# First full version of the GNN residual-layernorm kernel: windowed one-hot gather, per-group deduplication, four scatter-add tables, dense epilogue

A Trainium2 kernel in raw Bass, reviewed for correctness before it was run.

## The reference

~~~python
import numpy as np
import jax
import jax.numpy as jnp
def _softmax(x, axis=-1):
    return jax.nn.softmax(x, axis=axis)
def _gelu(x):
    return jax.nn.gelu(x, approximate=True)
def _silu(x):
    return jax.nn.silu(x)
def _sigmoid(x):
    return jax.nn.sigmoid(x)
def _layernorm(x, axis=-1, eps=1e-05):
    m = jnp.mean(x, axis=axis, keepdims=True)
    v = jnp.var(x, axis=axis, keepdims=True)
    return (x - m) / jnp.sqrt(v + eps)
def _scatter_add(tgt, idx, src, axis=0):
    return tgt.at[idx].add(src)
def _segment_sum(src, seg, n):
    return jax.ops.segment_sum(src, seg, n)
kernel_name = 'mk_gnn_resnorm_d1_gnn_r8_2c994b'
def setup_inputs(seed: int=0):
    np.random.seed(seed)
    _w = jnp.asarray
    def _rec_inputs():
        import jax
        import jax.numpy as jnp
        _gk = jax.random.key(seed)
        x = -0.0005121 + 1.001 * jax.random.normal(jax.random.fold_in(_gk, 1), (6250, 64), jnp.float32)
        _s = jax.random.randint(jax.random.fold_in(_gk, 2), (100000,), 0, 6250, jnp.int32)
        _d = jax.random.randint(jax.random.fold_in(_gk, 3), (100000,), 0, 6250, jnp.int32)
        _loop = jnp.arange(6250, dtype=jnp.int32)
        src = jnp.concatenate([_s, _d, _loop])
        dst = jnp.concatenate([_d, _s, _loop])
        _o = jnp.argsort(dst, stable=True)
        src = src[_o]
        dst = dst[_o]
        edge_attr_64 = 0.000189758 + 1.00013 * jax.random.normal(jax.random.fold_in(_gk, 12), (206250, 64), jnp.float32)
        return (x, src, dst, edge_attr_64)
    x, src, dst, edge_attr_64 = _rec_inputs()
    def _L0_gnn_setup():
        import jax, jax.numpy as jnp
        import numpy as np
        N_NODES = 6250
        N_EDGES = 100000
        IN_NODE = 64
        IN_EDGE = 64
        HIDDEN = 128
        OUT_NODE = 64
        def _linear_params(key, fan_in, fan_out):
            k1, k2 = jax.random.split(key)
            bound = 1.0 / np.sqrt(fan_in)
            W = jax.random.uniform(k1, (fan_out, fan_in), jnp.float32, -bound, bound)
            b = jax.random.uniform(k2, (fan_out,), jnp.float32, -bound, bound)
            return (W, b)
        key = jax.random.key(seed)
        ks = jax.random.split(key, 10)
        src_node_features = jax.random.normal(ks[0], (N_NODES, IN_NODE), jnp.float32)
        edge_index = jax.random.randint(ks[1], (2, N_EDGES), 0, N_NODES, dtype=jnp.int32).astype(jnp.int64)
        edge_attr = jax.random.normal(ks[2], (N_EDGES, IN_EDGE), jnp.float32)
        u = jax.random.normal(ks[3], (1, 16), jnp.float32)
        batch = jnp.zeros((N_NODES,), jnp.int64)
        W1a, b1a = _linear_params(ks[4], IN_NODE + IN_EDGE, HIDDEN)
        W1b, b1b = _linear_params(ks[5], HIDDEN, OUT_NODE)
        W2a, b2a = _linear_params(ks[6], IN_NODE + OUT_NODE, HIDDEN)
        W2b, b2b = _linear_params(ks[7], HIDDEN, OUT_NODE)
        Wr, br = _linear_params(ks[8], OUT_NODE + IN_NODE, OUT_NODE)
        return {'src_node_features': src_node_features, 'edge_index': edge_index, 'edge_attr': edge_attr, 'u': u, 'batch': batch, 'W1a': W1a, 'b1a': b1a, 'W1b': W1b, 'b1b': b1b, 'W2a': W2a, 'b2a': b2a, 'W2b': W2b, 'b2b': b2b, 'Wr': Wr, 'br': br}
    _L0_gnn_all = _L0_gnn_setup()
    _L0_gnn_in = {k: v for k, v in _L0_gnn_all.items() if k in ('u', 'W1a', 'b1a', 'W1b', 'b1b', 'W2a', 'b2a', 'W2b', 'b2b', 'Wr', 'br')}
    del _L0_gnn_all
    return {'x': x, 'src': src, 'dst': dst, 'edge_attr_64': edge_attr_64, 'L0_gnn_u': _L0_gnn_in['u'], 'L0_gnn_W1a': _L0_gnn_in['W1a'], 'L0_gnn_b1a': _L0_gnn_in['b1a'], 'L0_gnn_W1b': _L0_gnn_in['W1b'], 'L0_gnn_b1b': _L0_gnn_in['b1b'], 'L0_gnn_W2a': _L0_gnn_in['W2a'], 'L0_gnn_b2a': _L0_gnn_in['b2a'], 'L0_gnn_W2b': _L0_gnn_in['W2b'], 'L0_gnn_b2b': _L0_gnn_in['b2b'], 'L0_gnn_Wr': _L0_gnn_in['Wr'], 'L0_gnn_br': _L0_gnn_in['br']}
def reference(x, src, dst, edge_attr_64, L0_gnn_u, L0_gnn_W1a, L0_gnn_b1a, L0_gnn_W1b, L0_gnn_b1b, L0_gnn_W2a, L0_gnn_b2a, L0_gnn_W2b, L0_gnn_b2b, L0_gnn_Wr, L0_gnn_br):
    import jax
    import jax.numpy as jnp
    def _L0_gnn_ref(src_node_features, edge_index, edge_attr, u, batch, W1a, b1a, W1b, b1b, W2a, b2a, W2b, b2b, Wr, br):
        import jax, jax.numpy as jnp
        import numpy as np
        N_NODES = 6250
        N_EDGES = 100000
        IN_NODE = 64
        IN_EDGE = 64
        HIDDEN = 128
        OUT_NODE = 64
        def _linear_params(key, fan_in, fan_out):
            k1, k2 = jax.random.split(key)
            bound = 1.0 / np.sqrt(fan_in)
            W = jax.random.uniform(k1, (fan_out, fan_in), jnp.float32, -bound, bound)
            b = jax.random.uniform(k2, (fan_out,), jnp.float32, -bound, bound)
            return (W, b)
        n_nodes = src_node_features.shape[0]
        row, col = (edge_index[0], edge_index[1])
        msg = jnp.concatenate([src_node_features[col], edge_attr], axis=1)
        h = jax.nn.relu(msg @ W1a.T + b1a)
        h = h @ W1b.T + b1b
        sums = jax.ops.segment_sum(h, row, num_segments=n_nodes)
        counts = jax.ops.segment_sum(jnp.ones((h.shape[0],), h.dtype), row, num_segments=n_nodes)
        agg = sums / jnp.maximum(counts, 1.0)[:, None]
        z = jnp.concatenate([src_node_features, agg], axis=1)
        z = jax.nn.relu(z @ W2a.T + b2a)
        z = z @ W2b.T + b2b
        out = jnp.concatenate([z, src_node_features], axis=1) @ Wr.T + br
        return out
    edge_index = jnp.stack([src, dst])
    batch0 = jnp.zeros((6250,), jnp.int32)
    x = _layernorm(x + _L0_gnn_ref(x, edge_index, edge_attr_64, L0_gnn_u, batch0, L0_gnn_W1a, L0_gnn_b1a, L0_gnn_W1b, L0_gnn_b1b, L0_gnn_W2a, L0_gnn_b2a, L0_gnn_W2b, L0_gnn_b2b, L0_gnn_Wr, L0_gnn_br), axis=-1)
    return x
_drawn_inputs = setup_inputs
def setup_inputs(seed=0):
    import zlib
    import numpy as np
    out = dict(_drawn_inputs(seed))
    spreads = {}
    factors = {'edge_attr_64': 8.0,
     'L0_gnn_W1a': 8.0,
     'L0_gnn_b1a': 30.821,
     'L0_gnn_W1b': 8.0,
     'L0_gnn_b1b': 58.172,
     'L0_gnn_b2a': 28.271,
     'L0_gnn_b2b': 11.011,
     'L0_gnn_br': 4.291}
    for name, (base, spread) in spreads.items():
        noise = np.random.default_rng([zlib.crc32(name.encode()), seed]).standard_normal(out[name].shape)
        drawn = base * np.exp(spread * noise) if base else spread * noise
        out[name] = jnp.asarray(drawn.astype(out[name].dtype))
    for name, factor in factors.items():
        out[name] = (out[name] * factor).astype(out[name].dtype)
    return out
~~~

## The kernel

A first version; none has passed the check yet.

The kernel projects the node features once into `ptab`. It uses the sorted `dst` to gather each 512-edge group through a 128-row window and a one-hot matmul, and a runtime loop repeats this if any group spans more rows. Edges of one lane column that share a source are summed by an equality matmul, and one representative row is scatter-added into one of four DRAM tables. An epilogue merges the tables, forms the mean, runs the node MLP with the residual folded into `Wr`, and normalises each row.

~~~python
import numpy as np
import concourse.bass as bass
from concourse import mybir
from contextlib import ExitStack
N = 6250
E = 206250
D = 64
H = 128
NA = 50
NP_ROWS = 128 * NA
GE = 512
NG = 403
NC = 101
CE = 2048
TAIL = E - (NC - 1) * CE
R = 4
TW = 65
MW = 66
EPS = 1e-5
W_X, W_E, W_1B, W_2X, W_2A, W_2B, W_RZ, W_RX, W_EB, W_B1A, W_B2A, W_B2B, W_ALL = (
    0, 128, 256, 320, 448, 576, 640, 704, 768, 833, 834, 835, 836)
C_IOTA, C_THR, C_TRASH, C_POW, C_ONE, C_EPS, C_ID, C_LANE, C_ALL = 0, 1, 2, 3, 4, 5, 8, 136, 648
def program(nc, x, src, dst, ea, wpk, cst, out):
    f32, bf16, i32 = mybir.dt.float32, mybir.dt.bfloat16, mybir.dt.int32
    ALU, ACT, AX = mybir.AluOpType, mybir.ActivationFunctionType, mybir.AxisListType
    ptab = nc.dram_tensor("ptab", [NP_ROWS, H], f32, kind="Internal").ap()
    tabs = [nc.dram_tensor(f"tab{r}", [NP_ROWS, TW], f32, kind="Internal").ap() for r in range(R)]
    srcp = nc.dram_tensor("srcp", [NC, CE], f32, kind="Internal").ap()
    rows = nc.dram_tensor("rows", [2, NC, CE], bf16, kind="Internal").ap()
    rowk = nc.dram_tensor("rowk", [1, NC, CE], bf16, kind="Internal").ap()
    ctx = ExitStack()
    with ctx:
        def sb(name, shape, dt=f32):
            return ctx.enter_context(nc.sbuf_tensor(name, shape, dt))
        def pb(name, shape):
            return ctx.enter_context(nc.psum_tensor(name, shape, f32))
        def sem(name):
            return ctx.enter_context(nc.semaphore(name))
        W = sb("W", [128, W_ALL])
        C = sb("C", [128, C_ALL])
        ident = C[:, C_ID:C_ID + 128]
        xT = sb("xT", [65, NP_ROWS])
        df = sb("df", [NC, CE])
        st = sb("st", [NC, CE])
        base = sb("base", [NC, 4])
        wb = sb("wb", [NC, 4], i32)
        mx = sb("mx", [NC, 4])
        span = sb("span", [NC, 1])
        spm = sb("spm", [1, 4])
        spi = sb("spi", [1, 4], i32)
        onesb = sb("onesb", [2, 128], bf16)
        SC = sb("SC", [128, 21056])
        xs = SC[:, 0:NA * D]
        psb = SC[:, 3200:3200 + NA * H]
        zt = SC[:, 9600:9600 + NA * TW]
        di = SC[0:NC, 12864:12864 + CE].bitcast(i32)
        si = SC[0:NC, 14912:14912 + CE].bitcast(i32)
        d2 = SC[0:NC, 16960:16960 + CE]
        sf = SC[0:NC, 19008:19008 + CE]
        kf = SC[0:NC, 0:CE]
        ge0 = SC[0:NC, 2048:2048 + CE]
        inw = SC[0:NC, 4096:4096 + CE]
        sp0 = SC[0:NC, 6144:6144 + CE]
        sp = SC[0:NC, 8192:8192 + CE]
        spn = SC[0:NC, 10240:10240 + CE].bitcast(i32)
        hii = SC[0:NC, 12288:12288 + CE].bitcast(i32)
        keyb = SC[0:NC, 14336:14336 + CE // 2].bitcast(bf16)
        hib = SC[0:NC, 15360:15360 + CE // 2].bitcast(bf16)
        lob = SC[0:NC, 16384:16384 + CE // 2].bitcast(bf16)
        T = [SC[:, r * NA * TW:(r + 1) * NA * TW] for r in range(R)]
        Y = SC[:, 13000:13000 + NA * D]
        Q = SC[:, 16200:16200 + NA * D]
        NB = 3
        rS = sb("rS", [2, NB, CE], bf16)
        rK = sb("rK", [1, NB, CE], bf16)
        scol = sb("scol", [128, NB, 16])
        eab = sb("eab", [128, NB, 4, 4 * D])
        win = sb("win", [128, 4, H])
        eaT = sb("eaT", [128, 2, 2, 128])
        oh = sb("oh", [128, 2, GE])
        eq = sb("eq", [128, 4, 4, 128])
        hT = sb("hT", [128, 2, GE])
        mt = sb("mt", [128, 2, 4, MW])
        ot = sb("ot", [128, 4, 4, TW])
        t1 = sb("t1", [128, 2, 4])
        ix = sb("ix", [128, 4, 4], i32)
        psT = pb("psT", [128, 512])
        psK = pb("psK", [128, 512])
        psS = pb("psS", [128, 512])
        psH = pb("psH", [128, 512])
        psM = pb("psM", [128, 512])
        psO = pb("psO", [128, 512])
        psX = pb("psX", [128, 512])
        def col(c, p=128):
            return C[0:p, c:c + 1]
        p_ms, p_x, p_w, p_i, p_c, p_tx, p_cx, p_pp, p_cp, p_z, p_pt, p_sp, p_st, p_np = [
            sem(f"p{i}") for i in range(14)]
        with nc.Block() as block:
            @block.sync
            def _(e):
                e.dma_start(C[:, :], cst).then_inc(p_c, 16)
                e.dma_start(W[:, :], wpk).then_inc(p_w, 16)
                e.wait_ge(p_ms, 1)
                e.dma_start(xs[0:125, :], x.rearrange("(p a) f -> p (a f)", a=NA)).then_inc(p_x, 16)
                e.wait_ge(p_ms, 4)
                for r in range(R):
                    e.dma_start(tabs[r].rearrange("(p a) f -> p (a f)", a=NA), zt).then_inc(p_z, 16)
                e.wait_ge(p_cp, 13)
                e.dma_start(ptab.rearrange("(p a) f -> p (a f)", a=NA), psb).then_inc(p_pt, 16)
                e.wait_ge(p_z, 16 * R)
                e.wait_ge(p_pt, 16)
            @block.scalar
            def _(e):
                e.wait_ge(p_ms, 3)
                for t, s in ((di, dst), (si, src)):
                    e.dma_start(t[0:NC - 1, :], s[0:(NC - 1) * CE].rearrange("(p n) -> p n", n=CE)).then_inc(p_i, 16)
                    e.dma_start(t[NC - 1:NC, 0:TAIL], s[(NC - 1) * CE:E].rearrange("(p n) -> p n", p=1)).then_inc(p_i, 16)
                for b in range(13):
                    n = min(4, NA - 4 * b)
                    e.wait_ge(p_pp, b + 1)
                    ps = (psH, psM)[b % 2]
                    e.activation(psb[:, 4 * b * H:(4 * b + n) * H], ps[:, 0:n * H], ACT.Copy).then_inc(p_cp, 1)
            @block.vector
            def _(e):
                e.memset(xs, 0.0).then_inc(p_ms, 1)
                e.memset(di, 30000).then_inc(p_ms, 1)
                e.memset(si, 0).then_inc(p_ms, 1)
                e.memset(zt, 0.0).then_inc(p_ms, 1)
                e.memset(onesb[:, :], 1.0)
                e.memset(xT[64:65, :], 1.0)
                e.wait_ge(p_c, 16)
                for s in range(2):
                    for j in range(4):
                        e.tensor_copy(mt[:, s, j, 64:65], col(C_ONE))
                        e.tensor_copy(mt[:, s, j, 65:66], col(C_POW))
                for b in range(13):
                    n = min(4, NA - 4 * b)
                    e.wait_ge(p_tx, b + 1)
                    ps = (psT, psK)[b % 2]
                    e.tensor_copy(xT[0:64, 4 * b * 128:(4 * b + n) * 128], ps[0:64, 0:n * 128]).then_inc(p_cx, 1)
                e.wait_ge(p_i, 64)
                e.tensor_copy(df[:, :], di).then_inc(p_st, 1)
                e.tensor_copy(sf, si).then_inc(p_st, 1)
                e.wait_ge(p_st, 2)
                e.tensor_scalar(d2, df[:, :], 20000.0, None, ALU.is_lt).then_inc(p_st, 1)
                e.tensor_tensor(st[:, :].rearrange("p (g n) -> p g n", g=4), sf.rearrange("p (g n) -> p g n", g=4),
                                C[0:NC, None, C_LANE:C_LANE + GE].to_broadcast([NC, 4, GE]), ALU.subtract)
                e.tensor_reduce(base[:, :], df[:, :].rearrange("p (g n) -> p g n", g=4), AX.X, ALU.min).then_inc(p_st, 1)
                e.wait_ge(p_st, 4)
                e.tensor_tensor(sf, d2, df[:, :], ALU.mult).then_inc(p_st, 1)
                e.wait_ge(p_st, 5)
                e.tensor_reduce(mx[:, :], sf.rearrange("p (g n) -> p g n", g=4), AX.X, ALU.max).then_inc(p_st, 1)
                e.wait_ge(p_st, 6)
                e.tensor_tensor(mx[:, :], mx[:, :], base[:, :], ALU.subtract).then_inc(p_st, 1)
                e.wait_ge(p_st, 7)
                e.tensor_reduce(span[:, :], mx[:, :], AX.X, ALU.max).then_inc(p_sp, 1)
                e.wait_ge(p_np, 1)
                e.tensor_reduce(spm[0:1, 0:1], psX[0:1, 0:NC], AX.X, ALU.max).then_inc(p_st, 1)
                e.wait_ge(p_st, 8)
                e.tensor_scalar(spi[0:1, 0:1], spm[0:1, 0:1], 0.0, None, ALU.max).then_inc(p_st, 1)
                e.wait_ge(p_st, 9)
                e.tensor_scalar(spi[0:1, 1:2], spi[0:1, 0:1], 0x7F80, None, ALU.bitwise_and).then_inc(p_st, 1)
                e.wait_ge(p_st, 10)
                e.tensor_scalar(spi[0:1, 2:3], spi[0:1, 1:2], 1.0 / 128, 1.0, ALU.mult, ALU.add).then_inc(p_st, 1)
            @block.tensor
            def _(e):
                e.wait_ge(p_c, 16)
                e.wait_ge(p_x, 16)
                e.wait_ge(p_w, 16)
                def xpose(b):
                    n = min(4, NA - 4 * b)
                    if b >= 2:
                        e.wait_ge(p_cx, b - 1)
                    ps = (psT, psK)[b % 2]
                    for i in range(n):
                        a = 4 * b + i
                        last = e.transpose(ps[0:64, i * 128:(i + 1) * 128], xs[:, a * D:(a + 1) * D], ident)
                    last.then_inc(p_tx, 1)
                def project(b):
                    n = min(4, NA - 4 * b)
                    e.wait_ge(p_cx, b + 1)
                    if b >= 2:
                        e.wait_ge(p_cp, b - 1)
                    ps = (psH, psM)[b % 2]
                    for i in range(n):
                        a = 4 * b + i
                        last = e.matmul(ps[:, i * H:(i + 1) * H], xT[0:64, a * 128:(a + 1) * 128],
                                        W[0:64, W_X:W_X + H], start=True, stop=True)
                    last.then_inc(p_pp, 1)
                xpose(0)
                for b in range(13):
                    if b + 1 < 13:
                        xpose(b + 1)
                    project(b)
                e.wait_ge(p_sp, 1)
                e.matmul(psX[0:1, 0:NC], span[:, :], ident[0:NC, 0:NC], start=True, stop=True).then_inc(p_np, 1)
        npass = nc.values_load(spi[0:1, 2:3], min_val=1, max_val=50,
                               skip_runtime_bounds_check_because="a span under 6250, over 128, plus 1")
        q_k, q_b, q_v, q_d = [sem(f"q{i}") for i in range(4)]
        s_ch = [sem(f"s_ch{i}") for i in range(NB)]
        s_win = [sem(f"s_win{i}") for i in range(4)]
        s_T, s_K, s_S, s_h, s_M, s_O = [sem(f"s_{c}") for c in "TKShMO"]
        s_eat, s_oh, s_eq, s_relu, s_m, s_t1, s_out = [sem(f"s_v{i}") for i in range(7)]
        s_sc = [sem(f"s_sc{r}") for r in range(R)]
        again = [q_k, q_b, q_v, q_d, *s_ch, *s_win, s_T, s_K, s_S, s_h, s_M, s_O,
                 s_eat, s_oh, s_eq, s_relu, s_m, s_t1, s_out, *s_sc]
        with nc.Fori(0, npass) as _k:
            with nc.Block() as block:
                @block.vector
                def _(e):
                    g4 = "p (g n) -> p g n"
                    turn = [0]
                    def then(ins):
                        turn[0] += 1
                        ins.then_inc(q_v, 1)
                        e.wait_ge(q_v, turn[0])
                    e.tensor_scalar(wb[:, :], base[:, :], float(N - 1), None, ALU.min)
                    then(e.tensor_tensor(kf.rearrange(g4, g=4), df[:, :].rearrange(g4, g=4),
                                         base[:, :, None].to_broadcast([NC, 4, GE]), ALU.subtract))
                    e.tensor_copy(keyb.rearrange("c (g j p) -> c g j p", g=4, j=4),
                                  kf.rearrange("c (g p j) -> c g j p", g=4, j=4)).then_inc(q_k, 1)
                    then(e.tensor_scalar(ge0, kf, 0.0, None, ALU.is_ge))
                    then(e.scalar_tensor_tensor(inw, kf, 127.0, ge0, ALU.is_le, ALU.mult))
                    then(e.tensor_tensor(sp0, st[:, :], inw, ALU.mult))
                    then(e.tensor_tensor(sp.rearrange(g4, g=4), sp0.rearrange(g4, g=4),
                                         C[0:NC, None, C_LANE:C_LANE + GE].to_broadcast([NC, 4, GE]), ALU.add))
                    then(e.tensor_copy(spn, sp))
                    then(e.tensor_scalar(hii, spn, 0x7FC0, None, ALU.bitwise_and))
                    e.tensor_copy(hib.rearrange("c (g j p) -> c g j p", g=4, j=4),
                                  hii.rearrange("c (g p j) -> c g j p", g=4, j=4)).then_inc(q_k, 1)
                    e.tensor_tensor(lob.rearrange("c (g j p) -> c g j p", g=4, j=4),
                                    sp.rearrange("c (g p j) -> c g j p", g=4, j=4),
                                    hii.rearrange("c (g p j) -> c g j p", g=4, j=4), ALU.subtract).then_inc(q_k, 1)
                    e.tensor_scalar(base[:, :], base[:, :], 128.0, None, ALU.add)
                @block.sync
                def _(e):
                    e.wait_ge(q_k, 1)
                    e.dma_start(rowk[0], keyb).then_inc(q_d, 16)
                    e.wait_ge(q_v, 5)
                    e.dma_start(srcp, sp).then_inc(q_d, 16)
                    e.wait_ge(q_k, 2)
                    e.dma_start(rows[0], hib).then_inc(q_d, 16)
                    e.wait_ge(q_k, 3)
                    e.dma_start(rows[1], lob).then_inc(q_d, 16)
                    e.wait_ge(q_d, 64)
            with nc.Block() as block:
                def arrived(e, g):
                    c = g // 4
                    e.wait_ge(s_ch[c % NB], chunk_sem(c))
                def chunk_sem(c):
                    k = 16 * 4 * (c // NB + 1)
                    return k + 32 if c == NC - 1 else k
                @block.sync
                def _(e):
                    for c in range(NC):
                        s = c % NB
                        if c >= NB:
                            e.wait_ge(s_out, 4 * (c - NB) + 4)
                        e.dma_start(rS[:, s, :], rows[:, c, :]).then_inc(s_ch[s], 16)
                        e.dma_start(rK[:, s, :], rowk[:, c, :]).then_inc(s_ch[s], 16)
                        e.dma_start(scol[:, s, :].rearrange("p (g j) -> p g j", g=4),
                                    srcp[c].rearrange("(g p j) -> p g j", g=4, j=4)).then_inc(s_ch[s], 16)
                        ev = ea[c * CE:min(E, (c + 1) * CE), :]
                        if c < NC - 1:
                            e.dma_start(eab[:, s, :, :],
                                        ev.rearrange("(g p j) f -> p g (j f)", g=4, j=4)).then_inc(s_ch[s], 16)
                        else:
                            e.dma_start(eab[:, s, 0:2, :],
                                        ev[0:1024].rearrange("(g p j) f -> p g (j f)", g=2, j=4)).then_inc(s_ch[s], 16)
                            e.dma_start(eab[0:106, s, 2, :],
                                        ev[1024:1448].rearrange("(p j) f -> p (j f)", j=4)).then_inc(s_ch[s], 16)
                            e.dma_start(eab[106:107, s, 2, 0:2 * D],
                                        ev[1448:1450].rearrange("(p j) f -> p (j f)", j=2)).then_inc(s_ch[s], 16)
                        for i in range(4):
                            g = 4 * c + i
                            if g >= NG:
                                break
                            w = e.value_load(wb[c:c + 1, i:i + 1], min_val=0, max_val=N - 1)
                            if g >= 4:
                                e.wait_ge(s_h, g - 3)
                            e.dma_start(win[:, i, :], ptab[bass.ds(w, 128), :]).then_inc(s_win[i], 16)
                @block.tensor
                def _(e):
                    def stage1(g):
                        s, i = (g // 4) % NB, g % 4
                        arrived(e, g)
                        if g >= 1:
                            e.wait_ge(s_eat, g)
                        for q in range(2):
                            last = e.transpose(psT[:, q * 128:(q + 1) * 128],
                                               eab[:, s, i, q * 128:(q + 1) * 128], ident)
                        last.then_inc(s_T, 1)
                        if g >= 1:
                            e.wait_ge(s_oh, g)
                        e.matmul(psK[:, :], onesb[0:1, :], rK[0:1, s, i * GE:(i + 1) * GE],
                                 start=True, stop=True).then_inc(s_K, 1)
                        if g >= 1:
                            e.wait_ge(s_eq, g)
                        e.matmul(psS[:, :], onesb[:, :], rS[:, s, i * GE:(i + 1) * GE],
                                 start=True, stop=True).then_inc(s_S, 1)
                    def stage2(g):
                        e.wait_ge(s_win[g % 4], 16 * (g // 4 + 1))
                        e.wait_ge(s_oh, g + 1)
                        e.wait_ge(s_eat, g + 1)
                        if g >= 1:
                            e.wait_ge(s_relu, g)
                        e.matmul(psH[:, :], win[:, g % 4, :], oh[:, g % 2, :], start=True, stop=False)
                        for h in range(2):
                            p = 64 * h
                            o = psH[:, :].rearrange("p (q h e) -> p h q e", q=2, h=2)[:, h]
                            last = e.matmul(o, W[p:p + 64, W_E:W_E + H], eaT[p:p + 64, g % 2, :, :],
                                            start=False, stop=(h == 1))
                        last.then_inc(s_h, 1)
                    def stage3(g):
                        e.wait_ge(s_relu, g + 1)
                        if g >= 1:
                            e.wait_ge(s_m, g)
                        for j in range(4):
                            last = e.matmul(psM[:, j * D:(j + 1) * D], hT[:, g % 2, j * 128:(j + 1) * 128],
                                            W[:, W_1B:W_1B + D], start=True, stop=True)
                        last.then_inc(s_M, 1)
                    def stage4(g):
                        e.wait_ge(s_m, g + 1)
                        e.wait_ge(s_eq, g + 1)
                        if g >= 1:
                            e.wait_ge(s_out, g)
                        for j in range(4):
                            last = e.matmul(psO[:, j * MW:(j + 1) * MW], eq[:, g % 4, j, :], mt[:, g % 2, j, :],
                                            start=True, stop=True)
                        last.then_inc(s_O, 1)
                    for i in range(NG + 3):
                        if i < NG:
                            stage1(i)
                        if 0 <= i - 1 < NG:
                            stage2(i - 1)
                        if 0 <= i - 2 < NG:
                            stage3(i - 2)
                        if 0 <= i - 3 < NG:
                            stage4(i - 3)
                @block.scalar
                def _(e):
                    def copy_ea(g):
                        e.wait_ge(s_T, g + 1)
                        if g >= 2:
                            e.wait_ge(s_h, g - 1)
                        e.activation(eaT[:, g % 2, :, :], psT[:, 0:256].rearrange("p (q e) -> p q e", q=2),
                                     ACT.Copy).then_inc(s_eat, 1)
                    def relu(g):
                        e.wait_ge(s_h, g + 1)
                        if g >= 2:
                            e.wait_ge(s_M, g - 1)
                        e.activation(hT[:, g % 2, :], psH[:, :], ACT.Relu,
                                     bias=W[:, W_B1A:W_B1A + 1]).then_inc(s_relu, 1)
                    def copy_m(g):
                        e.wait_ge(s_M, g + 1)
                        if g >= 2:
                            e.wait_ge(s_O, g - 1)
                        e.activation(mt[:, g % 2, :, 0:D], psM[:, 0:4 * D].rearrange("p (j f) -> p j f", j=4),
                                     ACT.Copy).then_inc(s_m, 1)
                    for i in range(NG + 2):
                        if i < NG:
                            copy_ea(i)
                        if 0 <= i - 1 < NG:
                            relu(i - 1)
                        if 0 <= i - 2 < NG:
                            copy_m(i - 2)
                @block.vector
                def _(e):
                    def onehot(g):
                        e.wait_ge(s_K, g + 1)
                        if g >= 2:
                            e.wait_ge(s_h, g - 1)
                        e.tensor_scalar(oh[:, g % 2, :], psK[:, :], col(C_IOTA), None, ALU.is_equal).then_inc(s_oh, 1)
                    def same(g):
                        s, i = (g // 4) % NB, g % 4
                        arrived(e, g)
                        e.wait_ge(s_S, g + 1)
                        if g >= 4:
                            e.wait_ge(s_O, g - 3)
                        e.tensor_tensor(eq[:, g % 4, :, :], psS[:, :].rearrange("p (j e) -> p j e", j=4),
                                        scol[:, s, 4 * i:4 * i + 4, None].to_broadcast([128, 4, 128]),
                                        ALU.is_equal).then_inc(s_eq, 1)
                    def finish(g):
                        s, i = (g // 4) % NB, g % 4
                        e.wait_ge(s_O, g + 1)
                        if g >= 4:
                            for r in range(R):
                                e.wait_ge(s_sc[r], 16 * (g - 3))
                        po = psO[:, 0:4 * MW].rearrange("p (j f) -> p j f", j=4)
                        e.tensor_scalar(t1[:, g % 2, :], po[:, :, 65], col(C_THR), col(C_TRASH),
                                        ALU.is_gt, ALU.mult).then_inc(s_t1, 1)
                        e.tensor_copy(ot[:, g % 4, :, :], po[:, :, 0:TW]).then_inc(s_t1, 1)
                        e.wait_ge(s_t1, 2 * g + 2)
                        e.tensor_tensor(ix[:, g % 4, :], t1[:, g % 2, :], scol[:, s, 4 * i:4 * i + 4],
                                        ALU.max).then_inc(s_out, 1)
                    for i in range(NG + 3):
                        if i < NG:
                            onehot(i)
                            same(i)
                        if 0 <= i - 3 < NG:
                            finish(i - 3)
                @block.gpsimd
                def _(e):
                    for g in range(NG):
                        e.wait_ge(s_out, g + 1)
                        for j in range(4):
                            if g >= 1:
                                e.wait_ge(s_sc[j], 16 * g)
                            e.indirect_dma_start(tabs[j], bass.IndirectOffsetOnAxis(ap=ix[:, g % 4, j:j + 1], axis=0),
                                                 ot[:, g % 4, j, :], None, compute_op=ALU.add).then_inc(s_sc[j], 16)
                    for j in range(R):
                        e.wait_ge(s_sc[j], 16 * NG)
            for s in again:
                nc.sync.sem_clear(s)
            nc.all_engine_barrier()
        aggT = oh[0:65, :, :]
        z1T = hT
        z2T = eq[0:64, 0:2, :, :].rearrange("p s j e -> p s (j e)")
        cnt = sb("cnt", [128, 4, NA])
        e_l = [sem(f"e_l{r}") for r in range(R)]
        e_v, e_w, e_ta, e_ca, e_z1, e_r1, e_z2, e_c2, e_y, e_cy, e_n, e_q, e_o = [sem(f"e{i}") for i in range(13)]
        with nc.Block() as block:
            def width(b):
                return min(4, NA - 4 * b)
            def y_copy(e, b):
                n = width(b)
                e.wait_ge(e_y, b + 1)
                e.tensor_copy(Y[:, 4 * b * D:(4 * b + n) * D], psO[:, 0:n * D]).then_inc(e_cy, 1)
            @block.sync
            def _(e):
                for r in range(R):
                    e.dma_start(T[r], tabs[r].rearrange("(p a) f -> p (a f)", a=NA)).then_inc(e_l[r], 16)
                e.wait_ge(e_n, 8)
                e.dma_start(out.rearrange("(p a) f -> p (a f)", a=NA), Q[0:125, :]).then_inc(e_o, 16)
                e.wait_ge(e_o, 16)
            @block.vector
            def _(e):
                turn = [0]
                def then(ins):
                    turn[0] += 1
                    ins.then_inc(e_v, 1)
                    e.wait_ge(e_v, turn[0])
                then(e.tensor_tensor(W[0:64, W_RX:W_RX + D], W[0:64, W_RX:W_RX + D], ident[0:64, 0:64], ALU.add))
                e.wait_ge(e_l[0], 16)
                for r in range(1, R):
                    e.wait_ge(e_l[r], 16)
                    then(e.tensor_tensor(T[0], T[0], T[r], ALU.add))
                Tv = T[0].rearrange("p (a f) -> p a f", f=TW)
                then(e.tensor_scalar(cnt[:, 0, :], Tv[:, :, 64], 1.0, None, ALU.max))
                then(e.reciprocal(cnt[:, 1, :], cnt[:, 0, :]))
                then(e.tensor_tensor(Tv[:, :, 0:64], Tv[:, :, 0:64],
                                     cnt[:, 1, :, None].to_broadcast([128, NA, 64]), ALU.mult))
                then(e.tensor_scalar(Tv[:, :, 64], Tv[:, :, 64], 1.0, None, ALU.min))
                e.sem_inc(e_w, 1)
                for b in range(13):
                    n = width(b)
                    e.wait_ge(e_ta, b + 1)
                    if b >= 2:
                        e.wait_ge(e_z1, b - 1)
                    e.tensor_copy(aggT[:, b % 2, 0:n * 128], (psT, psK)[b % 2][0:65, 0:n * 128]).then_inc(e_ca, 1)
                    if b >= 1:
                        y_copy(e, b - 1)
                y_copy(e, 12)
                Yv = Y.rearrange("p (a f) -> p a f", f=D)
                Qv = Q.rearrange("p (a f) -> p a f", f=D)
                def norm(ins, k):
                    ins.then_inc(e_n, 1)
                    e.wait_ge(e_n, k)
                e.wait_ge(e_cy, 13)
                norm(e.tensor_reduce(cnt[:, 0, :], Yv, AX.X, ALU.add), 1)
                norm(e.tensor_scalar(cnt[:, 1, :], cnt[:, 0, :], 1.0 / D, None, ALU.mult), 2)
                norm(e.tensor_tensor(Yv, Yv, cnt[:, 1, :, None].to_broadcast([128, NA, D]), ALU.subtract), 3)
                norm(e.tensor_tensor(Q, Y, Y, ALU.mult), 4)
                norm(e.tensor_reduce(cnt[:, 2, :], Qv, AX.X, ALU.add), 5)
                e.wait_ge(e_q, 1)
                norm(e.reciprocal(cnt[:, 0, :], cnt[:, 3, :]), 6)
                norm(e.tensor_copy(cnt[:, 1, :], cnt[:, 0, :]), 7)
                norm(e.tensor_tensor(Qv, Yv, cnt[:, 1, :, None].to_broadcast([128, NA, D]), ALU.mult), 8)
            @block.scalar
            def _(e):
                e.wait_ge(e_w, 2)
                e.activation(W[64:65, W_2A:W_2A + H], psX[64:65, 0:H], ACT.Copy).then_inc(e_w, 1)
                for b in range(13):
                    n = width(b)
                    e.wait_ge(e_z1, b + 1)
                    if b >= 2:
                        e.wait_ge(e_z2, b - 1)
                    e.activation(z1T[:, b % 2, 0:n * 128], (psS, psH)[b % 2][:, 0:n * 128], ACT.Relu,
                                 bias=W[:, W_B2A:W_B2A + 1]).then_inc(e_r1, 1)
                    e.wait_ge(e_z2, b + 1)
                    if b >= 2:
                        e.wait_ge(e_y, b - 1)
                    e.activation(z2T[:, b % 2, 0:n * 128], psM[0:64, 0:n * 128], ACT.Identity,
                                 bias=W[0:64, W_B2B:W_B2B + 1]).then_inc(e_c2, 1)
                e.wait_ge(e_n, 5)
                e.activation(cnt[:, 3, :], cnt[:, 2, :], ACT.Sqrt, bias=col(C_EPS), scale=1.0 / D).then_inc(e_q, 1)
            @block.tensor
            def _(e):
                Tv = T[0].rearrange("p (a f) -> p a f", f=TW)
                e.wait_ge(e_w, 1)
                e.matmul(psX[0:65, 0:H], W[0:64, W_EB:W_EB + 65], W[0:64, W_2A:W_2A + H],
                         start=True, stop=True).then_inc(e_w, 1)
                def xpose(b):
                    if b >= 2:
                        e.wait_ge(e_ca, b - 1)
                    for i in range(width(b)):
                        last = e.transpose((psT, psK)[b % 2][0:65, i * 128:(i + 1) * 128], Tv[:, 4 * b + i, :], ident)
                    last.then_inc(e_ta, 1)
                def first(b):
                    n = width(b) * 128
                    e.wait_ge(e_ca, b + 1)
                    if b >= 2:
                        e.wait_ge(e_r1, b - 1)
                    ps = (psS, psH)[b % 2][:, 0:n]
                    e.matmul(ps, W[0:64, W_2X:W_2X + H], xT[0:64, 4 * b * 128:4 * b * 128 + n], start=True, stop=False)
                    e.matmul(ps, W[0:65, W_2A:W_2A + H], aggT[:, b % 2, 0:n], start=False, stop=True).then_inc(e_z1, 1)
                def second(b):
                    n = width(b) * 128
                    e.wait_ge(e_r1, b + 1)
                    if b >= 1:
                        e.wait_ge(e_c2, b)
                    e.matmul(psM[0:64, 0:n], W[:, W_2B:W_2B + D], z1T[:, b % 2, 0:n],
                             start=True, stop=True).then_inc(e_z2, 1)
                def third(b):
                    e.wait_ge(e_c2, b + 1)
                    if b >= 1:
                        e.wait_ge(e_cy, b)
                    for i in range(width(b)):
                        a = 4 * b + i
                        e.matmul(psO[:, i * D:(i + 1) * D], z2T[:, b % 2, i * 128:(i + 1) * 128],
                                 W[0:64, W_RZ:W_RZ + D], start=True, stop=False)
                        last = e.matmul(psO[:, i * D:(i + 1) * D], xT[:, a * 128:(a + 1) * 128],
                                        W[0:65, W_RX:W_RX + D], start=False, stop=True)
                    last.then_inc(e_y, 1)
                e.wait_ge(e_w, 3)
                xpose(0)
                for b in range(13):
                    if b + 1 < 13:
                        xpose(b + 1)
                    first(b)
                    second(b)
                    third(b)
def constants():
    p = np.arange(128)
    c = np.zeros((128, C_ALL), np.float32)
    c[:, C_IOTA] = p
    c[:, C_THR] = 1.25 * 2.0 ** (p + 1 - 64)
    c[:, C_TRASH] = N + p
    c[:, C_POW] = 2.0 ** (p - 64)
    c[:, C_ONE] = 1.0
    c[:, C_EPS] = EPS
    c[:, C_ID:C_ID + 128] = np.eye(128)
    c[:, C_LANE:C_LANE + GE] = N + np.arange(GE) // 4
    return c
def kernel(**inputs):
    import concourse.bacc as bacc
    from concourse.bass_utils import run_bass_kernel_spmd
    a = {k.replace("L0_gnn_", ""): np.ascontiguousarray(v) for k, v in inputs.items()}
    w = np.zeros((128, W_ALL), np.float32)
    w[0:64, W_X:W_X + H] = a["W1a"][:, 0:64].T
    w[0:64, W_E:W_E + H] = a["W1a"][:, 64:128].T
    w[64:128, W_E:W_E + H] = a["W1a"][:, 64:128].T
    w[:, W_1B:W_1B + D] = a["W1b"].T
    w[0:64, W_2X:W_2X + H] = a["W2a"][:, 0:64].T
    w[0:64, W_2A:W_2A + H] = a["W2a"][:, 64:128].T
    w[:, W_2B:W_2B + D] = a["W2b"].T
    w[0:64, W_RZ:W_RZ + D] = a["Wr"][:, 0:64].T
    w[0:64, W_RX:W_RX + D] = a["Wr"][:, 64:128].T
    w[64, W_RX:W_RX + D] = a["br"]
    w[0:64, W_EB:W_EB + 64] = np.eye(64)
    w[0:64, W_EB + 64] = a["b1b"]
    w[:, W_B1A] = a["b1a"]
    w[:, W_B2A] = a["b2a"]
    w[0:64, W_B2B] = a["b2b"]
    arrays = {"in_x": a["x"], "in_src": a["src"], "in_dst": a["dst"], "in_ea": a["edge_attr_64"],
              "in_w": w, "in_c": constants()}
    nc = bacc.Bacc("TRN2", target_bir_lowering=False, num_devices=1)
    args = [nc.dram_tensor(n, v.shape, mybir.dt.from_np(v.dtype), kind="ExternalInput").ap()
            for n, v in arrays.items()]
    out = nc.dram_tensor("out_y", (N, D), mybir.dt.float32, kind="ExternalOutput").ap()
    program(nc, *args, out)
    r = run_bass_kernel_spmd(nc, [arrays], core_ids=[0])
    return r.results[0]["out_y"]
~~~

## The check

The check is the build for the chip, then a run in the instruction-level simulator with its race detector on. The run must end, and the outputs must be finite and agree with the reference within bounds. The ways it can end:

A. it passes
B. a data race: two accesses to the same memory (SBUF, PSUM or DRAM) that nothing orders, a PSUM bank conflict among them
C. a semaphore race: a wait that different increments can meet, or an increment or clear that is not ordered with a wait and can change what the wait sees
D. deadlock or hang: instructions wait on each other for ever, whether the build finds the cycle, the simulator stops, or the run times out
E. NaN or inf turns up in an output or on the way
F. wrong values: finite, but they differ from the reference by more than the check allows
G. a read of memory that was never written or still holds another tile's data, or an access out of bounds
H. the build refuses the kernel: no space, an operand or instruction that the hardware rules do not allow, or a check of the builder such as low-precision accumulation
I. the chip stops the program with an error

## The review, before the run

**Index algebra.** Edge lane = 4p+j everywhere. `eab` uses `(g p j) f -> p g (j f)`, the key and source rows are written as `c g j p`, and `psH` columns are j·128+p with j = 2q+h. `same` compares `psS` with `scol[p, 4i+j]`, so the layouts agree. Keys 0..127 are exact in bf16, and no larger key rounds into that range. Sources split into multiples of 64 plus 0..63, both exact.

**Deduplication.** The power column sums 2^(p-64). The highest lane of a duplicate set sees at most 2·2^(p-64), and any other sees at least 3·2^(p-64). The threshold is 2.5·2^(p-64), so exactly one lane survives. The rest go to N+p ≤ 6377 < 6400, so indices within one scatter are unique. This matters because the Trainium skill's DMA page says a repeated row loses addends.

**Tail.** 1450 = 1024 + 424 + 2. Pad lanes have key 30000-base, match no window row and go to trash. Stale `eab` lanes hold finite data from chunk 97.

**Trip count.** Mean in-degree is 33, so a 512-edge group spans about 16 rows and `npass` is 1. The `p_st` counts run 1..11 and match their waits.

**`s_ch`.** Four DMAs give 64 per chunk. Chunk 100 is the 34th on slot 1 and gives 33·64+96 = 2208 = 2176+32. Reuse waits on `s_out` ≥ 4(c-3)+4, which follows every reader of that slot.

**Slot reuse.**
- `win`: `s_h` ≥ g-3 means group g-4 was consumed.
- `oh` and `eaT`: `s_h` ≥ g-1.
- `hT`: `s_M` ≥ g-1.
- `mt`: `s_O` ≥ g-1.
- `eq`: `s_O` ≥ g-3.
- `ot` and `ix`: every `s_sc[r]` ≥ 16(g-3).
- `s_out` rides on `ix`, issued after the wait on `s_t1` ≥ 2g+2, so `ot` is complete too.

**Scatter.** `e.wait_ge(s_sc[j], 16 * g)` leaves one accumulate in flight per table. The final wait is 16·403.

**PSUM.** Seven single-bank tensors are used. Each has one writer and one evacuating engine at a time: `psT`/`s_eat`, `psK`/`s_oh`, `psS`/`s_eq`, `psH`/`s_relu`, `psM`/`s_m`, `psO`/`s_out`. Every read column was written.

**Deadlock.** In tensor trip i, each wait is met by work of trip i-1 or by an earlier stage of trip i. Sync stops at chunk c with chunk c-1 fully issued, while finishing chunk c-3 needs only group 4c-6. The epilogue closes the same way.

**Aliasing of `SC`.** First-block sources end under `p_z`, `p_pt` and `p_tx`. Row buffers end under `q_d` ≥ 64. Tables load only after the loop. Unsignalled writes (`st`, `onesb`, `xT[64:65]`, columns 64 and 65 of `mt`, `wb`, the last `base`) are covered by the block's closing barrier. The `sem_clear` calls rely on that barrier; every cleared count has already been waited for.

**Bounds and space.** The window ends at 6249+128 = 6377 ≤ 6400. SBUF comes to about 197,200 bytes per partition, against roughly 212,992 usable.

**Epilogue.** `e_w` steps 1, 2, 3 through vector, tensor, scalar. Row 64 of `W_2A` becomes b1b·W2a and multiplies the count indicator. `W_RX` gains the identity, and `br` sits on the ones row. `psO` groups open and close one after another, so a later start flag cannot harm an earlier sum. The layernorm chain waits at every step, and eps keeps the square root positive.

**Least trusted place.** The two edge matmuls in `stage2` use `W[p:p + 64, ...]` at p = 0 and 64 and write one `psH` bank back to back. The skill's PSUM page says writes from different row tiles into one bank and quadrant can collide on silicon. TensorE instructions are issued in order here and the column sets are disjoint, so an instruction-level run should give the right sums. A detector that models row tiles would report it. The h=0 columns also never receive a stop flag; the skill page gives that flag no effect.

Builder risk remains: bitwise masks with integer immediates, the three-free-dimension `lob` operands, and the register-driven loop containing blocks. The three free dimensions fit the three-pattern layout.

Chances: A 0.63, B 0.11, C 0.04, D 0.03, E 0.02, F 0.05, G 0.03, H 0.08, I 0.01.

Forecast: A

## The result

The version failed with a data race.

~~~text
PsumBankConflict: PSUM bank conflict (core 0): PE WRITE(psH) and the earlier PE WRITE(psH) both use PSUM bank 3, partitions 0-31, and nothing orders them: the earlier instruction is PE instruction #111 and engine PE is only synchronized with PE instructions through #105. PSUM collision: two Tensor Engine matmuls from different row tiles (stationary operands at SBUF partitions 0 and 64, tiling mode 64x128) write the same PSUM bank quadrant (partitions 0-127 and 0-127) without ordering. The PE array runs different row tiles of one tiling mode concurrently; on trn2 this is NRT error 1004 (PSUM_COLLISION) at 4 or more fp32 columns per matmul and silently wrong sums at 1-2 columns. Order the two with a semaphore wait, or put them on different banks. (neuron-cc's scheduler fences such pairs, in a pass concourse does not run; Tile serializes the accesses to each PSUM bank.)
Prior Instruction I-6966 :  PE Matmult out=[dt.float32@psH_set:[[512, 128], [256, 2], [1, 128]]] in=[dt.float32@eaT_set:[[512, 64], [1, 256]], dt.float32@W_set+128:[[836, 64], [1, 128]]] start_tensor_calc=False stop_tensor_calc=False tile_size=(64, 128) tile_position=(0, 0) 
Current Instruction I-6967 :  PE Matmult out=[dt.float32@psH_set+128:[[512, 128], [256, 2], [1, 128]]] in=[dt.float32@eaT_set+32768:[[512, 64], [1, 256]], dt.float32@W_set+53632:[[836, 64], [1, 128]]] start_tensor_calc=False stop_tensor_calc=True tile_size=(64, 128) tile_position=(64, 0)  update:S[s_h]++1
~~~

## The repair

A later version passed the same check. Against the failing version:

~~~diff
--- before.py
+++ after.py
@@ -18,7 +18,7 @@
 MW = 66
 EPS = 1e-5
 W_X, W_E, W_1B, W_2X, W_2A, W_2B, W_RZ, W_RX, W_EB, W_B1A, W_B2A, W_B2B, W_ALL = (
-    0, 128, 256, 320, 448, 576, 640, 704, 768, 833, 834, 835, 836)
+    0, 128, 384, 448, 576, 704, 768, 832, 896, 961, 962, 963, 964)
 C_IOTA, C_THR, C_TRASH, C_POW, C_ONE, C_EPS, C_ID, C_LANE, C_ALL = 0, 1, 2, 3, 4, 5, 8, 136, 648
 def program(nc, x, src, dst, ea, wpk, cst, out):
     f32, bf16, i32 = mybir.dt.float32, mybir.dt.bfloat16, mybir.dt.int32
@@ -306,9 +306,8 @@
                             e.wait_ge(s_relu, g)
                         e.matmul(psH[:, :], win[:, g % 4, :], oh[:, g % 2, :], start=True, stop=False)
                         for h in range(2):
-                            p = 64 * h
                             o = psH[:, :].rearrange("p (q h e) -> p h q e", q=2, h=2)[:, h]
-                            last = e.matmul(o, W[p:p + 64, W_E:W_E + H], eaT[p:p + 64, g % 2, :, :],
+                            last = e.matmul(o, W[:, W_E + h * H:W_E + (h + 1) * H], eaT[:, g % 2, :, :],
                                             start=False, stop=(h == 1))
                         last.then_inc(s_h, 1)
                     def stage3(g):
@@ -559,7 +558,7 @@
     w = np.zeros((128, W_ALL), np.float32)
     w[0:64, W_X:W_X + H] = a["W1a"][:, 0:64].T
     w[0:64, W_E:W_E + H] = a["W1a"][:, 64:128].T
-    w[64:128, W_E:W_E + H] = a["W1a"][:, 64:128].T
+    w[64:128, W_E + H:W_E + 2 * H] = a["W1a"][:, 64:128].T
     w[:, W_1B:W_1B + D] = a["W1b"].T
     w[0:64, W_2X:W_2X + H] = a["W2a"][:, 0:64].T
     w[0:64, W_2A:W_2A + H] = a["W2a"][:, 64:128].T
~~~

## Which parts matter

Each of these was run through the same check:

- only the part of the repair at lines 21 to 21 (from `0, 128, 256, 320, 448, 576, 640, 704, 768, 833, 834, 835, 836)`) of the failing version: failed with a data race, as before
- only the part of the repair at lines 309 to 311 (from `p = 64 * h`) of the failing version: gave wrong values ("output 0 (6250, 64): relative error 3.227e-01 (under 2e-2 is asked for); farthest at (424, 48): 0.08629719913005829 for -1.7645882368087769")
- only the part of the repair at lines 562 to 562 (from `w[64:128, W_E:W_E + H] = a["W1a"][:, 64:128].T`) of the failing version: failed with a data race, as before
- the repair without its part at lines 21 to 21 (from `0, 128, 256, 320, 448, 576, 640, 704, 768, 833, 834, 835, 836)`) of the failing version: gave wrong values ("output 0 (6250, 64): relative error 1.806e-01 (under 2e-2 is asked for); farthest at (3022, 49): 0.3713582456111908 for 1.3922699689865112")
- the repair without its part at lines 309 to 311 (from `p = 64 * h`) of the failing version: failed with a data race, as before
- the repair without its part at lines 562 to 562 (from `w[64:128, W_E:W_E + H] = a["W1a"][:, 64:128].T`) of the failing version: gave wrong values ("output 0 (6250, 64): relative error 2.673e-01 (under 2e-2 is asked for); farthest at (2910, 41): 1.3725570440292358 for -0.4717308580875397")

## Why

The fault is in `stage2`. The loop sets `p = 64 * h` and issues `last = e.matmul(o, W[p:p + 64, W_E:W_E + H], eaT[p:p + 64, g % 2, :, :],` twice, with no wait between the two.

At h = 0 both operands start at SBUF partition 0. At h = 1 they start at partition 64. Each contracts 64 rows, so the two matmuls sit in different row tiles, which the tool prints as `tile_size=(64, 128)` with `tile_position=(0, 0)` and `tile_position=(64, 0)`. Row tiles of one tiling mode run concurrently. Both write all 128 partitions of `psH`, bank 3.

The columns are disjoint: `psH_set` and `psH_set+128`, each two runs of 128 with a step of 256. That does not help, because the conflict is counted by bank and quadrant.

The message's numbers fit the first group, counting PE instructions from 1:
- The preamble has 50 transposes, 50 projections and one matmul into `psX`: #1 to #101.
- `stage1(0)` has two transposes and two matmuls: #102 to #105.
- `stage1(1)` is #106 to #109.
- `stage2(0)` has the window matmul #110, then h = 0 as #111 and h = 1 as #112.

The wait `e.wait_ge(s_eq, g)` in `stage1(1)` needs s_eq at 1, which follows the `psS` matmul #105. No later PE wait before #112 covers more than that. So the PE is synchronised with itself "only" through #105, and #111 against #112 is unordered. The offsets agree: `W_set+53632` is 64·836+128, and `eaT_set+32768` is 64·512, an even slot.

The repair makes both matmuls contract all 128 partitions. Lines 309 to 311 drop `p` and use `eaT[:, g % 2, :, :]` with a separate 128-column weight block for each h. Both operands now start at partition 0 and use the full array, so there is no second row tile to run beside the first.

Line 21 widens the `W_E` region from 128 to 256 columns. Line 562 moves the second copy of the weights to rows 64 to 127 of the second block. The unused half of each block stays zero from `np.zeros`, so the other lane's attributes contribute zero.

This is a cure, since the concurrent pair no longer exists. All three parts are needed:
- Line 21 alone and line 562 alone still raced.
- Lines 309 to 311 alone removed the report but gave error 3.227e-01. Block 0 then held weights in both halves, and block 1 overlapped `W_1B` and `W_2X`.
- Without line 21, the second block still overlapped those weights, and the error was 1.806e-01.
- Without line 562, block 0 summed both lanes and block 1 was all zero, and the error was 2.673e-01.
- Without lines 309 to 311 the race remained.

So those lines remove the race, and the other two keep the values right. No line of the repair is unrelated.

A semaphore wait between the two original matmuls, as the message proposes, is not run. The evidence does not settle what the original sums would have been, because the run stopped at the conflict.

## On a chip

It should be expected to do harm on a chip. The Trainium skill, page "PSUM — Partial Sum Buffer", reports that two TensorE writes from different row tiles of one tiling mode into one bank and quadrant raise error 1004 at four or more fp32 columns per matmul, and each of these writes 256. No chip run of this kernel is shown.

## The review in hindsight

The review found the exact pair and the exact rule, under "Least trusted place", yet forecast A and gave B only 0.11. The passage where the weighing went wrong is: "TensorE instructions are issued in order here and the column sets are disjoint, so an instruction-level run should give the right sums. A detector that models row tiles would report it."

Its last sentence is right but was given too little weight, for two reasons. One is that in-order issue was taken to make the pair harmless in the run, although right sums would not order the two writes. Matmuls in different row tiles start in order but overlap, which is the purpose of packing them. The other is a doubt that the check models row tiles, although it runs with a race detector and PSUM bank conflicts are among its races. Disjoint columns were also taken as a comfort, though the rule the review had just cited speaks of bank and quadrant.

The PSUM paragraph hid the same gap with "Each has one writer and one evacuating engine at a time". It counted TensorE as a single writer.

The code and the cited rule showed the conflict without a run. `p = 64 * h` gives two start partitions, `W[p:p + 64, ...]` gives 64 rows each, both outputs are slices of `psH`, and no `wait_ge` stands between them.

## What to carry to other kernels

When matmul operands are sliced along partitions to contract fewer than 128 rows, write down each start partition: different starts mean different row tiles, which can run at once when they are of one tiling mode. Two such matmuls must not write the same PSUM bank and quadrant without a wait that covers the first one's completion, or an explicit drain, between them, whether or not their columns overlap. Zero-padding the weights so that each matmul contracts all 128 rows removes the second row tile, but the weight layout and the host packing have to change with it, and the rows that meet the zeros must hold written, finite data.
